# A change to a kernel

A Trainium2 kernel in raw Bass. Each change is traced through the code before it is run; then its result is given, and at the end why.

## The inputs

The reference program's inputs, by name, type and shape:

~~~text
x: float32 [4, 512, 128]
ctx_1024: float32 [4, 32, 128]
mask_BxSxS2_bf1: bool [4, 512, 32]
mask_BxS2_bf1: bool [4, 32]
mask_BxS2_ff1: float32 [4, 32]
L0_xattn_qkv_w: float32 [384, 128]
L0_xattn_qkv_b: float32 [384]
L0_xattn_sa_out_w: float32 [128, 128]
L0_xattn_sa_out_b: float32 [128]
L0_xattn_in_proj_w: float32 [384, 128]
L0_xattn_in_proj_b: float32 [384]
L0_xattn_mha_out_w: float32 [128, 128]
L0_xattn_mha_out_b: float32 [128]
L0_xattn_lin1_w: float32 [512, 128]
L0_xattn_lin1_b: float32 [512]
L0_xattn_lin2_w: float32 [128, 512]
L0_xattn_lin2_b: float32 [128]
L0_xattn_ln1_g: float32 [128]
L0_xattn_ln1_b: float32 [128]
L0_xattn_ln2_g: float32 [128]
L0_xattn_ln2_b: float32 [128]
L0_xattn_ln3_g: float32 [128]
L0_xattn_ln3_b: float32 [128]
L0_ffn_w_switch: float32 [128, 8]
L0_ffn_b_switch: float32 [8]
L0_ffn_w1: float32 [8, 128, 512]
L0_ffn_b1: float32 [8, 512]
L0_ffn_w2: float32 [8, 512, 128]
L0_ffn_b2: float32 [8, 128]
L1_xattn_Wq: float32 [128, 128]
L1_xattn_Wkv: float32 [128, 256]
L1_xattn_Wo: float32 [128, 128]
L1_ffn_slot_query: float32 [1, 16, 128]
L1_ffn_d_Wq: float32 [128, 128]
L1_ffn_d_Wk: float32 [128, 128]
L1_ffn_d_Wv: float32 [128, 128]
L1_ffn_d_Wo: float32 [128, 128]
L1_ffn_d_bq: float32 [128]
L1_ffn_d_bk: float32 [128]
L1_ffn_d_bv: float32 [128]
L1_ffn_d_bo: float32 [128]
L1_ffn_c_Wq: float32 [128, 128]
L1_ffn_c_Wk: float32 [128, 128]
L1_ffn_c_Wv: float32 [128, 128]
L1_ffn_c_Wo: float32 [128, 128]
L1_ffn_c_bq: float32 [128]
L1_ffn_c_bk: float32 [128]
L1_ffn_c_bv: float32 [128]
L1_ffn_c_bo: float32 [128]
L1_ffn_e_ln_g: float32 [16, 128]
L1_ffn_e_ln_b: float32 [16, 128]
L1_ffn_e_W1: float32 [16, 128, 512]
L1_ffn_e_b1: float32 [16, 512]
L1_ffn_e_Wg: float32 [16, 128, 512]
L1_ffn_e_bg: float32 [16, 512]
L1_ffn_e_W2: float32 [16, 512, 128]
L1_ffn_e_b2: float32 [16, 128]
L2_xattn_Wq: float32 [64, 128]
L2_xattn_Wk: float32 [64, 128]
L2_xattn_Wv: float32 [64, 128]
L2_xattn_Wout: float32 [128, 64]
L2_ffn_w_g: float32 [128, 8]
L2_ffn_c_fc: float32 [8, 128, 512]
L2_ffn_c_proj: float32 [8, 512, 128]
L3_xattn_wq: float32 [128, 128]
L3_xattn_bq: float32 [128]
L3_xattn_wk: float32 [128, 128]
L3_xattn_bk: float32 [128]
L3_xattn_wv: float32 [128, 128]
L3_xattn_bv: float32 [128]
L3_xattn_wo: float32 [128, 128]
L3_xattn_bo: float32 [128]
L3_ffn_router_w: float32 [8, 128]
L3_ffn_w1: float32 [8, 128, 256]
L3_ffn_b1: float32 [8, 256]
L3_ffn_w2: float32 [8, 256, 128]
L3_ffn_b2: float32 [8, 128]
~~~

## The kernel

This version passes the check below. Parts that the changes do not touch are left out, as marked.

~~~python
from contextlib import ExitStack
import numpy as np
import concourse.bass as bass
from concourse import mybir
ALU = mybir.AluOpType
ACT = mybir.ActivationFunctionType
AX = mybir.AxisListType
F32 = mybir.dt.float32
BF16 = mybir.dt.bfloat16
F32R = mybir.dt.float32r
U8 = mybir.dt.uint8
U32 = mybir.dt.uint32
P = 128
B = 4
S = 512
D = 128
NK = 32
C = S // P
E = 8
# ... lines 20 to 22 left out
CAP0 = int(0.5 * B * S / E)
CAP2 = int(2 * 1.25 * B * S / E)
# ... lines 25 to 55 left out
SEQ0 = [("fuse",), ("stats", None, "x", "only"), ("turn", "in", D, None, None), ("out", "L0so"),
# ... lines 57 to 60 left out
        ("stats", "out", "r"), ("scale", "x3"), ("gain",), ("stats", "x3", "x", "also"),
        ("turn", "x", D, None, None), ("router", "wr0"),
        ("count", "m0"), ("invert",)]
SEQ1 = [("stats", "m0", "x", "only"), ("turn", "x", D, None, None), *folded("L1"),
        ("stats", "out2", "x"), ("scale", "xn"), ("turn", "xn", D, None, "CB"), ("project", "Dk"), ("values",),
        ("dscore", 0), ("dscore", 1), ("dnorm",), ("dturn",), ("daverage",)]
SEQ2 = [*attention("CB"), ("out", "CBo"),
        ("stats", "out", "x", "only"), ("turn", "x", D, None, None), *folded("L2"),
        ("stats", "out2", "x", "also"), ("turn", "x", D, None, None), ("router", "wr2"), ("count", "m2"), ("place", "m2"), ("turn", "xs", D, None, None)]
CHOICE = SEQ2.index(("router", "wr2"))
SEQ3 = [("sum",), ("stats", "m2", "x"), ("scale", "xn"), ("turn", "xn", D, None, "L3"), ("project", "L3q"), *attention("L3"),
        ("out", "L3o"), ("stats", "out", "x"), ("scale", "xn"), ("turn", "xn", D, None, None), ("router", "wr3"), ("gap",), ("first",)]
AHEAD = 2 * B
LEAD = 6
BUSY_TURN = (4, 5, 5, 4)
NORM_X3 = 4
# ... lines 77 to 83 stand in the diff
LAST_TURN = sum(q[0] == "turn" for q in SEQ0 + SEQ1 + SEQ2 + SEQ3) - 1
TURNS_TO_SLOTS = sum(q[0] == "turn" for q in SEQ0 + SEQ1)
ALL_TURNS = [q[1] for q in SEQ0 + SEQ1 + SEQ2 + SEQ3 if q[0] == "turn"]
MIX_TURN = {q[3:]: i for i, q in enumerate(ALL_TURNS) if q.startswith("mix")}
def tiles_of(k):
    return BY_TOKEN[ALL_TURNS[k][3:]] if ALL_TURNS[k].startswith("mix") else tuple(range(B))
def told(k):
    return sum(q not in ("x", "xs", "in") for q in ALL_TURNS[:k])
def turns(k, t):
    return sum(len(tiles_of(i)) for i in range(k)) + sum(i <= t for i in tiles_of(k))
def wavefront(make, seq, late=None, rising=None):
    stages = [make[name](*how) if name in make else None for name, *how in seq]
    for step in range(len(stages) + B - 1):
        order = list(reversed(range(B)))
        if late and 0 <= step - B + 1 < len(seq) and seq[step - B + 1][0] == late:
            order = order[1:] + order[:1]
# ... lines 100 to 148 left out
def constants():
# ... lines 150 to 157 left out
    out[:, slice(*CON_AT["tokid"])] = 2 * S * (np.arange(B * C) // C) + 2 * C * p[:, None] + np.arange(B * C) % C
# ... lines 159 to 177 left out
def build(nc, ins, out):
    ctx = ExitStack()
    with ctx:
# ... lines 181 to 191 left out
        xnR = under("xnR", [P, B, S])
        xn = sb("xn", [P, B * C, D])
        xTR = under("xTR", [P, B, S])
        xT = sb("xT", [P, B, S])
        qTR = under("qTR", [P, B, S])
        qT = sb("qT", [P, B, S])
        bigR = under("bigR", [P, 4, B, S])
        rank_hot = under("rank_hot", [P, B * C, P], BF16)
        big = sb("big", [P, 4, B, S])
# ... lines 201 to 230 left out
        kr = under("kr", [P, NL0])
        kr_w = sb("kr_w", [P, NL0])
# ... lines 233 to 245 left out
        rz = sb("rz", [P, S])
        ring_flat = ring[:, :, :].rearrange("p a b -> p (a b)")
        w3 = moe_w[:, 0:E // 2, :].rearrange("p a (c n) -> p (a c) n", c=2)
        w1_high = {"m2": ring_r[:, :, :].rearrange("p a b -> p (a b)")[:, 0:E * 512].rearrange("p (e n) -> p e n", e=E),
                   "m3": moe_r[:, E // 2:E // 2 + E // 4, :].rearrange("p a (c n) -> p (a c) n", c=4)}
        w1_low = {"m2": moe_r[:, :, 0:512],
# ... lines 252 to 264 left out
        kf_t = xT[:, 0, 0:2 * B * NK]
# ... lines 266 to 284 left out
        have = sb("have", [P, 2 * B * C])
# ... lines 286 to 322 left out
        row_d = nc.dram_tensor("row0", (B * S, D), F32, kind="Internal").ap()
        tok_d = {"m2": nc.dram_tensor("tok2", (E * CAP2, D + 1), F32, kind="Internal").ap()}
        res_d = {"m0": nc.dram_tensor("res0", (B * S, D), F32, kind="Internal").ap(),
                 "m2": nc.dram_tensor("res2", (2 * B * S, D), F32, kind="Internal").ap()}
# ... lines 327 to 335 left out
        ld_m2 = sem("ld_m2")
# ... lines 337 to 344 left out
        gy_mm, gy_sb = sem("gy_mm"), sem("gy_sb")
# ... lines 346 to 374 left out
        x_high, x_low, low_ready = sem("x_high"), sem("x_low"), sem("low_ready")
        o_var, o_rstd = sem("o_var"), sem("o_rstd")
        slot_mm, slot_rows, slot_zero, e_h, e_silu, ey_use = (
            sem(n) for n in ("slot_mm", "slot_rows", "slot_zero", "e_h", "e_silu", "ey_use"))
        def W(name):
            return sq[:, slice(*SQ_AT[name])]
        def V(name, i=0, n=None):
            lo, hi = COL_AT[name]
            return col[:, lo + i:lo + i + (n or 1)]
        def ROW(name):
            return row[:, slice(*ROW_AT[name])]
        def K(name):
            return con[:, slice(*CON_AT[name])]
        ident = K("ident")
        choosers = sq[:, SQ_AT["wr0"][0]:SQ_AT["wr2"][1]]
        def bc(ap, shape, axes):
# ... lines 391 to 398 stand in the diff
                "L2": vr[0:64, :, :].rearrange("p b (c k) -> p b c k", c=C)}
        keys_in = V("ctxT", 0, B * NK)
        block = ctx.enter_context(nc.Block())
        def by_expert(ap):
            return ap.rearrange("p (k m) -> p k m", m=QT)[:, :, 0:P].rearrange("p k (j c) -> p k j c", c=32)[:, :, :, 0:B]
        def slot_cols(ap, order):
            return ap.rearrange(f"p (j k b) -> p {order}", j=4, b=B)
        def slot_unit(j):
            i, at = j // 3 % SLOT_BUFS, slice(512 * (j % 3), 512 * (j % 3) + 512)
            if i < RING:
                return ring[:, i, at]
            if i < 2 * RING:
                return moe_w[:, :, :].rearrange("p a b -> p (a b)")[:, 1536 * (i - RING):1536 * (i - RING + 1)][:, at]
            if i == 2 * RING:
                return kv[:, at]
            return kr_w[:, at] if j % 3 < 2 else rz[:, :]
        EY_ALL = 2 * SE // 3 + QK
        PLACED = {"m0": dict(cap=CAP0, eg=2, ranks=1, whole=0), "m2": dict(cap=CAP2, eg=1, ranks=2, whole=1)}
        for a in PLACED.values():
            a["nb"] = a["cap"] // P
            a["n"] = E - a["whole"]
            a["steps"] = a["cap"] // P
            a["groups"] = a["n"] // a["eg"]
# ... lines 422 to 427 stand in the diff
            return big[:, 2:4, t, :].rearrange("p g (c n) -> p g c n", c=C)[:, :, c, :]
        def moe_load(sp, name, w, F, done):
            for e in range(E):
                sp.dma_start(w[:, e, 0:F], ins[name + "w1"][e]).then_inc(done, 16)
                sp.dma_start(w[:, e, F:2 * F].rearrange("p (c n) -> p c n", n=D),
                             ins[name + "w2"][e].rearrange("(c p) n -> p c n", p=P)).then_inc(done, 16)
        whole_low = kr[:, :].rearrange("p (a n) -> p a n", a=2)
        whole_y = xn
        def diagonal(j):
            if j < 24:
                return ring_flat[:, E * 512 + B * D + P * j:E * 512 + B * D + P * (j + 1)]
            return kr_w[:, S + P * (j - 24):S + P * (j - 23)] if j < 28 else rz[:, P * (j - 28):P * (j - 27)]
        def stores(name, experts):
            before = 0 if name == "m0" else 16 * PLACED["m0"]["nb"] * E // 2
            return before + 16 * PLACED[name]["nb"] * experts
        @block.sync
        def _(sp):
            for t in range(B):
                sp.dma_start(x[:, C * t:C * t + C, :], ins["x"][t].rearrange("(c p) d -> p c d", p=P)).then_inc(ld_x[t], 16)
            sp.dma_start(row[:, 0:ROW_1], ins["row"][:, 0:ROW_1].to_broadcast([P, ROW_1])).then_inc(ld_r0, 16)
            sp.dma_start(sq[:, SQ_AT["L0q"][0]:SQ_AT["L0o"][1]], ins["sq"][:, SQ_AT["L0q"][0]:SQ_AT["L0o"][1]]).then_inc(ld_w, 16)
            sp.dma_start(row[:, ROW_1:], ins["row"][:, ROW_1:].to_broadcast([P, ROW_N - ROW_1])).then_inc(ld_r, 16)
            sp.dma_start(neg_in, ins["neg"]).then_inc(ld_r, 16)
            sp.dma_start(sq[:, SQ_AT["L0o"][1]:], ins["sq"][:, SQ_AT["L0o"][1]:]).then_inc(ld_w2, 16)
            sp.dma_start(wout2[:, :], ins["wout2"]).then_inc(ld_w2, 16)
            moe_load(sp, "m0", moe_w, 512, ld_m0)
            sp.wait_ge(zeroed, 1)
            for name, a in PLACED.items():
                nb = E * a["nb"]
                if name == "m2":
                    sp.dma_start(tok_d[name].rearrange("(p b) d -> p b d", b=nb), bc(zero[:, :], [P, nb, D + 1], [1])).then_inc(cleared, 16)
# ... lines 459 to 478 left out
            def rows_away():
                for t in range(B):
                    sp.wait_ge(tok_act, 4 * ROW_SCALE + t + 1)
                    sp.dma_start(row_d[t * S:(t + 1) * S, :].rearrange("(c p) d -> p c d", p=P), xn[:, C * t:C * t + C, :]).then_inc(rows_eb_out, 16)
            def placed_traffic(name, k):
                a = PLACED[name]
                g0 = PLACED["m0"]["groups"]
                if name == "m2":
                    sp.wait_ge(sent, SENT)
                for g in range(a["groups"] if name == "m2" else 0):
                    if g >= 2:
                        sp.wait_ge(gT_s, g0 + g - 1)
                    rows = slice((a["whole"] + g) * a["gb"] * P, (a["whole"] + g + 1) * a["gb"] * P)
# ... lines 492 to 495 left out
                for t in range(B):
                    if name == "m0":
                        sp.dma_start(yg0[:, C * t:C * t + C, :], res_d[name][t * S:(t + 1) * S, :].rearrange("(c p) d -> p c d", p=P)).then_inc(back[t], 16)
                    else:
                        sp.dma_start(yg[:, t, :, :, :].rearrange("p k c d -> p (k c) d"),
                                     res_d[name][2 * t * S:2 * (t + 1) * S, :].rearrange("(p a) d -> p a d", p=P)).then_inc(back[t], 16)
            for q in range(RING):
                slot_load(q)
            rows_away()
            placed_traffic("m0", 0)
            for q in range(RING, SLOT_BUFS):
                slot_load(q)
            sp.wait_ge(att_ready, B)
            sp.dma_start(eb1, ins["eb1"]).then_inc(rows_eb_out, 16)
            sp.dma_start(ebg, ins["ebg"]).then_inc(rows_eb_out, 16)
            for q in range(SLOT_BUFS, SE):
                sp.wait_ge(ey_use, q - SLOT_BUFS + 1)
                slot_load(q)
# ... lines 514 to 519 stand in the diff
                sp.dma_start(out[t].rearrange("(c p) d -> p c d", p=P), x[:, C * t:C * t + C, :]).then_inc(rows_eb_out, 16)
            sp.wait_ge(rows_eb_out, EB_IN + 16 * B)
        @block.tensor
        def _(pe):
            mm = nc.tensor.matmul
            n = dict(turn=0, proj=0, smax=0, att=0, blk=0, g=0, h=0, normed=0, after_average=0, mix=0, raw=0)
            source = {"xn": xn, "xs": xs, "x": x, "in": x}
            wq = {"L0q": W("L0q"), "Dk": W("Dk"), "CBq": W("CBq"), "L3q": W("L3q")}
            wout = {"L0so": W("L0v"), "L0o": W("L0o"), "CBo": W("CBo"), "L3o": W("L3o")}
            wr = {k: W(k) for k in ("wr0", "wr2", "wr3")}
            def turn(src, width, affine, fold):
                k = n["turn"]
                n["turn"] += 1
                mixes = src.startswith("mix")
                n["raw"] += src == "x"
                tok, raw_k = told(k), n["raw"]
                normed = None if n["after_average"] or mixes or src in ("x", "in") else n["normed"] - 1
                n["after_average"] = 0
                def stage(t):
# ... lines 539 to 544 left out
                    elif src == "x":
                        pe.wait_ge(sum_ready, 4 * raw_k + t - 3)
                    elif src != "xs":
# ... lines 548 to 559 left out
            def project(name):
# ... lines 561 to 564 left out
                def stage(t):
                    pe.wait_ge(xT_ready, turns(k, t))
                    mm(ps[2 * t + 1][0:width, :], w, xT[:, t, :], start=True, stop=True).then_inc(proj_mm, 1)
                return stage
            def out_tokens(name):
# ... lines 570 to 573 left out
                def stage(t):
# ... lines 575 to 582 left out
                    for c in range(C):
                        last = mm(ps[2 * t + 1][:, cols(c)], xT[0:width, t, cols(c)], w, start=True, stop=True)
                    last.then_inc(out_mm, 1)
                return stage
            def up(f):
                k, blk = n["turn"] - 1, n["blk"]
                n["blk"] += 1
                def stage(t):
# ... lines 591 to 595 left out
                    mm(ps[2 * t + 1 - f % 2][:, :], W("L0l1")[:, cols(f)], xT[:, t, :], start=True, stop=True).then_inc(blk_mm[t], 1)
# ... lines 597 to 687 left out
            def fscore(name):
                k, R = n["turn"] - 1, ATT[name]["R"]
                n["smax"] += 1
                def stage(t):
                    pe.wait_ge(xT_ready, turns(k, t))
                    pe.wait_ge(f_sb, 3)
                    for q in range(C):
                        c = chunk_at(name, q)
                        last = mm(ps[2 * t + 1][:, R * q:R * (q + 1)], xT[:, t, cols(c)], KF[name][:, t, :], start=True, stop=True)
# ... lines 697 to 712 left out
            def router(name):
                k = n["turn"] - 1
                n["normed"] += name in ("wr0", "wr2")
                def stage(t):
# ... lines 717 to 719 left out
                    for c in range(C):
                        last = mm(ps[2 * t + 1][:, c * E:(c + 1) * E], xT[:, t, cols(c)], wr[name], start=True, stop=True)
                    last.then_inc(lg_mm, 1)
                return stage
            def values():
                k = n["turn"] - 1
                def stage(t):
                    pe.wait_ge(xT_ready, turns(k, t))
                    for c in range(C):
                        last = mm(ps[2 * t][:, cols(c)], xT[:, t, cols(c)], W("Dv"), start=True, stop=True)
# ... lines 730 to 762 left out
            def count(name):
                k = 0 if name == "m0" else 1
                def stage(t):
                    pe.wait_ge(oh_ready, 4 * k + t + 1)
                    if name == "m0" and t == 0:
# ... lines 768 to 794 left out
            def keys():
                def stage(t):
                    if t == 0:
                        pe.wait_ge(ld_w, 16)
                        pe.wait_ge(fused, 2)
                        mm(ps[6][:, P:P + 2 * E], rz[:, 0:P], choosers, start=True, stop=True)
# ... lines 801 to 845 left out
                last.then_inc(f_mm, 1)
            def count_second():
                nb = B * C
                for c in range(nb):
                    mm(ps[1][:, 0:(nb + 1) * E], ones[:, :], bc(oh[:, c, :], [P, nb + 1, E], [1]), start=c == 0, stop=False)
                pe.wait_ge(oh_ready, 2 * B + 1)
                o = ps[1][:, E:(nb + 1) * E]
                mm(o, tri[:, :], oh[:, nb:2 * nb, :].rearrange("p a b -> p (a b)"), start=False, stop=False)
                for c in range(nb - 1):
                    last = mm(o[:, (c + 1) * E:], ones[:, :], bc(oh[:, nb + c, :], [P, nb - 1 - c, E], [1]),
                              start=False, stop=c == nb - 2)
                last.then_inc(cum_mm, 1)
            def keep_busy(bank, times):
                for _ in range(times):
                    mm(bank[:, :], ones[:, :], bc(tri[:, :], [P, C, P], [1]), start=True, stop=True)
            def product(o, high, low, x_high_, x_low_):
# ... lines 862 to 868 stand in the diff
                def hidden(t):
                    pe.wait_ge(low_ready, t + 1)
                    for f in range(4):
                        if t >= 1:
                            pe.wait_ge(h_act, n["h"] - 3)
                        product(ps[2 + f][:, :], w1_high["m2"][:, 0, cols(f)], w1_low["m2"][:, 0, cols(f)],
                                qTR[:, t, :], whole_low[:, t % 2, :])
                        n["h"] += 1
# ... lines 877 to 892 stand in the diff
                a = PLACED[name]
                nb, gb, eg, N = a["nb"], a["gb"], a["eg"], a["N"]
                if name == "m2":
                    pe.wait_ge(idx_ready, 2 * B)
                    pe.wait_ge(x_high, 1)
                    count_second()
                if name == "m0":
                    mm(ps[2][:, 0:SLOTS], W("Dq"), V("sqT", 0, SLOTS), start=True, stop=True).then_inc(dq_mm, 1)
                    fold_weights()
                if name == "m2":
                    whole_expert(loaded)
                    pe.wait_ge(idx_ready, 2 * B + 1)
                for att in prepares:
                    prepare(att, keys_in)
                if name == "m2":
                    pe.wait_ge(sent, SENT)
                    keep_busy(ps[7], BUSY // 2 + 2)
                g0, h0 = n["g"], n["h"]
                pe.wait_ge(loaded, 32 * E)
                if name == "m2":
                    pe.wait_ge(split, 8)
                def turn_group(g):
                    if name == "m2":
# ... lines 916 to 920 left out
                    for b in range(gb):
                        last = nc.tensor.transpose(ps[b // 4][:, cols(b % 4)], xg[:, g % 2, b * (D + 1):b * (D + 1) + D] if name == "m2" else xg0[:, g * gb + b, :], ident)
                    last.then_inc(gT_m, 1)
                    n["g"] += 1
                def hidden(i, between=None):
                    g, e = i // eg, i + a["whole"]
                    pe.wait_ge(gT_s, g0 + g + 1)
                    at = (i % eg) * a["cap"]
                    if name == "m0" and i == 0:
                        pe.wait_ge(qblk_ready, 1)
                    for f in range(4):
                        if name == "m0" and i == 0 and f == 3:
                            pe.wait_ge(f_sb, 2)
                        if name == "m2" and i == 0 and f == 2:
                            turn_group(1)
                        for j in range(a["pieces"]):
                            u = n["h"] - h0
                            if u >= 4:
                                pe.wait_ge(h_act, n["h"] - 3)
                            tokens = slice(at + j * N, at + (j + 1) * N)
                            if name == "m2":
                                high, low = w1_high[name][:, e, cols(f)], w1_low[name][:, e, cols(f)]
                                product(ps[2 + u % 4][:, 0:N], high, low, xg_high[:, g % 2, tokens], xg_low[:, g % 2, tokens])
                            else:
                                mm(ps[2 + u % 4][:, 0:N], moe_w[:, e, cols(f)], xgT[:, g % 2, tokens],
                                   start=True, stop=True).then_inc(h_mm, 1)
                            n["h"] += 1
                        if between:
                            between(f)
                    if i % eg == eg - 1 and g + 2 < a["groups"]:
                        turn_group(g + 2)
                    return n["h"]
                def results(i, units, blocks=range(nb)):
                    e = i + a["whole"]
                    pe.wait_ge(h_act, units)
                    for b in blocks:
                        q = i * nb + b
                        if q >= 2 or name == "m2":
                            pe.wait_ge(gy_sb, done0[name] + q - 1)
                        o = ps[6 + q % 2][:, cols(0)]
                        for f in range(4):
                            last = mm(o, hid[:, i % 2, f, cols(b)], moe_w[:, e, 512 + P * f:512 + P * f + P],
                                      start=f == 0, stop=f == 3 and bias is None)
                        if bias is not None:
                            last = mm(o, ident[0:E, e:e + 1].to_broadcast([E, P]), bias[:, :], start=False, stop=True)
                        last.then_inc(gy_mm, 1)
                turn_group(0)
                units = hidden(0)
                if name == "m0":
                    turn_group(1)
                early = a["n"] - 2 if name == "m2" else a["n"]
                for i in range(early):
                    nxt = hidden(i + 1) if i + 1 < a["n"] else None
                    results(i, units)
                    units = nxt
                if name == "m0":
                    fold_values()
                else:
                    between = lambda f: results(early, units, (range(0, 2), range(2, 4), range(4, nb), ())[f])
                    results(early + 1, hidden(early + 1, between))
# ... lines 981 to 995 left out
            def mixture(w, F, loaded, bias):
                FC = F // P
                units = list(mix_units)
                def hidden(i):
                    e, t = divmod(i, B)
                    for f in range(FC):
                        pe.wait_ge(h_act, n["h"] - 5)
                        mix_product(e, t, f, ps[(i * FC + f) % 6][:, :])
                    return n["h"]
                def outputs(i):
# ... lines 1006 to 1008 left out
                    elif i >= 2:
# ... lines 1010 to 1020 left out
                def bias_rows(tiles):
                    pe.wait_ge(gT_sb, 1)
                    for t in tiles:
# ... lines 1024 to 1028 left out
                pe.wait_ge(loaded, 32 * E)
                for i in range(B, LEAD):
                    units.append(hidden(i))
                pe.wait_ge(h_act, units[B - 1])
                for i in range(E * B):
                    if i == B:
                        bias_rows((0, 1))
                        units.append(hidden(i + LEAD))
# ... lines 1037 to 1040 left out
                    if i != B and i + LEAD < E * B:
                        units.append(hidden(i + LEAD))
            def slot_experts():
# ... lines 1044 to 1059 left out
                for i in range(2 * SE):
# ... lines 1061 to 1065 left out
                    elif i % 3 == 2:
# ... lines 1067 to 1073 left out
                for k in range(QK):
                    w = [unit(2 * SE + 4 * k + j) for j in range(4)]
                    for f in range(4):
                        for j in range(4):
                            last = mm(ps[5][quad(j), 0:D], uTm[:, f, quad(4 * k + j)], w[j][:, cols(f)],
                                      start=k == 0 and f == 0, stop=k == QK - 1 and f == 3)
                    last.then_inc(ey_use, 1)
                pe.wait_ge(slot_rows, 5)
                nc.tensor.transpose(ps[7][:, 0:P], orow[:, :], ident).then_inc(slot_mm, 1)
                pe.wait_ge(slot_rows, 6)
                prepare("CB", oT[:, :, :].rearrange("p b s -> p (b s)"))
            wavefront(make, SEQ0)
            placed("m0", 0, ld_m0, b2m0, [])
            pe.wait_ge(gy_st[1], stores("m0", PLACED["m0"]["n"] // 2))
            keep_busy(ps[2], BUSY - 4)
            wavefront(make, SEQ1)
# ... lines 1090 to 1095 stand in the diff
        @block.scalar
        def _(act):
            A = nc.scalar.activation
            n = dict(turn=0, proj=0, blk=0, h=0, moe=0, norm=0, scale=0, smax=0)
            def turn(src, width, affine, fold):
                k = n["turn"]
                n["turn"] += 1
                def stage(t):
                    if t not in tiles_of(k):
                        return
                    act.wait_ge(turned, turns(k, t))
                    if affine:
                        A(xT[:, t, :], ps[2 * t][:, :], ACT.Identity, bias=V("b" + affine), scale=V("g" + affine)).then_inc(xT_ready, 1)
                    elif src == "soft":
                        A(big[:, 0, t, 256:256 + P * width], ps[2 * t][:, 0:P * width], ACT.Identity).then_inc(xT_ready, 1)
                    elif src == "xs":
                        A(xT[:, t, :], ps[2 * t + 1][:, :], ACT.Identity).then_inc(xT_ready, 1)
                        A(qTR[:, t, :], ps[2 * t + 1][:, :], ACT.Identity).then_inc(x_high, 1)
                    else:
                        A(xT[:, t, :], ps[2 * t][:, :], ACT.Identity).then_inc(xT_ready, 1)
# ... lines 1116 to 1189 left out
                    if also and t == B - 1:
                        round_keys("L0")
                return stage
            def router(name):
                return scale({"wr0": "rows", "wr2": "xs"}[name]) if name != "wr3" else None
            def round_keys(name):
                a = ATT[name]
                if name == "CB":
                    for t in range(B):
                        act.wait_ge(kb_ready, B * KV[name] + t + 1)
                        A(KR[name][0:a["PD"], t, :], KB[name][0:a["PD"], t, :], ACT.Identity).then_inc(kr_ready, 1)
                    return
                act.wait_ge(kb_ready, B * KV[name] + B)
                A(KR[name][0:a["PD"], :, :], KB[name][0:a["PD"], :, :], ACT.Identity).then_inc(kr_ready, B)
            make = dict(stats=stats, scale=scale, turn=turn, project=project, prob=prob, up=up, dscore=dscore, dturn=dturn, score=counted, fscore=counted, fsoft=fsoft, router=router)
            def chances():
# ... lines 1206 to 1214 stand in the diff
                        A(hid[:, t % 2, f, 0:S], ps[2 + f][:, :], fn).then_inc(h_act, 1)
                        n["h"] += 1
            def placed(name, k, fn, bias):
                a = PLACED[name]
                for i in range(a["n"]):
                    e = i + a["whole"]
                    if name == "m2" and i == 2:
                        round_keys("L3")
                    if i >= 2 or name == "m2":
                        act.wait_ge(gy_mm, done0[name] + (a["steps"] * (i - 1) if i else -1))
                    for f in range(4):
                        for j in range(a["pieces"]):
                            u = n["h"] - units0[name]
                            act.wait_ge(h_mm, n["h"] + 1)
                            A(hid[:, i % 2, f, j * a["N"]:(j + 1) * a["N"]], ps[2 + u % 4][:, 0:a["N"]], fn,
                              bias=V(bias, e * 4 + f) if bias else 0.0).then_inc(h_act, 1)
                            n["h"] += 1
            def mix_unit(e, t, f):
                act.wait_ge(h_mm, n["h"] + 1)
                bank = ps[2 * t + f] if e == 0 else ps[(2 * (e * B + t) + f) % 6]
                A(big[:, 2 * (e % 2) + f, t, :], bank[:, :], ACT.Gelu, bias=V("m3b1", 2 * e + f)).then_inc(h_act, 1)
# ... lines 1236 to 1255 left out
            A(early[:, :], half[:, 0:1], ACT.Identity)
            act.wait_ge(ld_vo, 16)
            A(xT[:, 0, 0:D], W("L0v"), ACT.Identity, scale=-1.0 / D, accum_out=gs[:, 0:1]).then_inc(vo_centred, 1)
            act.wait_ge(vo_centred, 1)
            A(W("L0v"), W("L0v"), ACT.Identity, bias=gs[:, 0:1]).then_inc(vo_centred, 1)
            act.wait_ge(ld_c, 32)
            wavefront(make, SEQ0)
            placed("m0", 0, ACT.Relu, "m0b1")
            wavefront(make, SEQ1)
            queries = project("CBq")
            for t in range(B):
                queries(t)
            act.wait_ge(e_h, 1)
            A(eu, uu, ACT.Silu).then_inc(e_silu, 1)
            act.wait_ge(e_h, 2)
            A(eg, gg, ACT.Silu).then_inc(e_silu, 1)
# ... lines 1272 to 1279 stand in the diff
        @block.vector
        def _(dve):
            v = nc.vector
            n = dict(chain=0, out=0, smax=0, att=0, lg=0, norm=0, fold=0, two=0, mix=0, soft=0, raw=0)
            nb = B * C
            def link(i):
                n["chain"] += 1
                i.then_inc(dve_chain, 1)
                dve.wait_ge(dve_chain, n["chain"])
            def chunks(t):
                return slice(C * t, C * t + C)
            def stats(added, dst, raw=None, also=None):
                n["norm"] += 1
                n["raw"] += bool(raw and added)
                fold, out_k, raw_k = n["fold"], n["out"], n["raw"]
                if added in ("out", "out2", "m2"):
                    n["out"] += 1
                d = r if dst == "r" else x
                def stage(t):
# ... lines 1299 to 1320 left out
                    elif added == "out2":
# ... lines 1322 to 1326 left out
                    elif added == "x3":
# ... lines 1328 to 1331 left out
                    elif added == "m2":
                        dve.wait_ge(out_mm, 4 * out_k + t + 1)
                        link(v.tensor_tensor(x[:, tt, :], x[:, tt, :], ps[2 * t][:, :].rearrange("p (c d) -> p c d", c=C), ALU.add))
                    elif added:
# ... lines 1336 to 1405 left out
            def mix(name):
# ... lines 1407 to 1424 left out
                def stage(t):
# ... lines 1426 to 1431 left out
                    link(v.reciprocal(rz[:, :], ps[2 * t + 1][:, :]))
                    dve.wait_ge(av_mm, 4 * att + t + 1)
                    v.tensor_tensor(xT[:, t, :], ps[2 * t][:, :], rz[:, :], ALU.mult).then_inc(tok_ready, 1)
                return stage
            def router(name):
                k, norm = n["lg"], n["norm"]
                n["lg"] += 1
                def stage(t):
# ... lines 1440 to 1446 left out
                    elif name == "wr3":
# ... lines 1448 to 1499 left out
            def count(name):
                k = 0 if name == "m0" else 1
                def stage(t):
                    dve.wait_ge(cum_mm, 4 * k + t + 1)
                    counted = ps[2 * t][:, 0:C * E].rearrange("p (c e) -> p c e", e=E)
                    if name == "m2":
# ... lines 1506 to 1522 left out
            def prepared(name):
# ... lines 1524 to 1531 left out
                o, i_ = kts[0:a["PD"], 0:B * a["nk"]], ps[kb_][0:a["PD"], 0:B * a["nk"]]
                b = {"L0": "L0bk", "L3": "L3bk", "CB": "CBbk"}.get(name)
                if b:
                    v.tensor_scalar(o, i_, V(b), None, ALU.add).then_inc(k_sb, 1)
                else:
                    v.tensor_copy(o, i_).then_inc(k_sb, 1)
                dve.wait_ge(v_mm, k + 1)
                RB, PD = a["RB"], a["PD"]
                o = vr[0:RB, :, 0:PD]
                i_ = ps[vb_][0:RB, 0:B * PD].rearrange("p (b d) -> p b d", b=B)
                b = {"L0": "L0mvb", "L3": "L3vb", "CB": "CBvb"}.get(name)
                if b:
                    v.tensor_tensor(o, i_, bc(ROW(b)[0:RB, :], [RB, B, PD], [1]), ALU.add).then_inc(v_sb, 1)
                else:
                    v.tensor_copy(o, i_).then_inc(v_sb, 1)
            def out(name):
                if name != "L0so":
                    return None
                def stage(t):
                    if t == 0:
                        dve.wait_ge(fuse_mm, 1)
                        v.tensor_scalar(rz[:, 0:P], ident, -1.0 / D, None, ALU.add)
# ... lines 1554 to 1605 left out
            def set_masks():
                dve.wait_ge(ld_s, 16 * (6 + 4))
                for i_ in range(2):
                    v.tensor_scalar(madd_t[:, :, 2 * i_:2 * i_ + 2, :],
                                    mask_tok[:, :, :].rearrange("p (t j i) k -> p t i j k", j=2, i=2)[:, :, i_, :, :], -1.0, BIG, ALU.add, ALU.mult)
                v.tensor_scalar(madd2[:, :, :], mask2[:, :, :], -1.0, BIG, ALU.add, ALU.mult)
                v.tensor_scalar(m3c[:, :], mask3c[:, :], -1.0, 1e4, ALU.add, ALU.mult)
                v.tensor_copy(row0_r[:, :], ident[:, 0:1])
                v.tensor_scalar(m3r[:, :, :], mask3[:, :, :], -1.0, 1e4 / ATT["L3"]["scale"], ALU.add, ALU.mult).then_inc(set_up, 1)
            def second_largest(normed=True):
                v.scalar_tensor_tensor(out=lg2[:, :, :], in0=oh[:, 0:nb, :], scalar=-BIG, in1=lg[:, :, :],
                                       op0=ALU.mult, op1=ALU.add)
                i = v.tensor_tensor(ga[:, :, :], lg[:, :, :], bc(gm[:, :], [P, nb, E], [2]), ALU.subtract)
                n["two"] += 1
                if normed:
                    i.then_inc(gate_e, 1)
                else:
                    link(i)
            def whole_low_of(t):
                dve.wait_ge(x_high, t + 1)
                if t >= 2:
# ... lines 1627 to 1633 stand in the diff
                nb_, gb_, eg = a["nb"], a["gb"], a["eg"]
                g0 = 0 if name == "m0" else PLACED["m0"]["groups"]
                def group(g):
                    dve.wait_ge(gT_m, g0 + g + 1)
                    if g >= 2:
                        dve.wait_ge(h_mm, units0[name] + 4 * a["pieces"] * eg * (g - 1))
                    for j in range(0, gb_, 4):
                        m = min(4, gb_ - j)
                        piece = slice(j * P, (j + m) * P)
                        if name == "m2":
                            link(v.tensor_copy(xg_high[:, g % 2, piece], ps[j // 4][:, 0:m * P]))
                            v.tensor_tensor(xg_low[:, g % 2, piece], ps[j // 4][:, 0:m * P], xg_high[:, g % 2, piece].bitcast(F32),
                                            ALU.subtract)
                        else:
                            i = v.tensor_copy(xgT[:, g % 2, piece], ps[j // 4][:, 0:m * P])
                    if name == "m2":
                        number = xg[:, g % 2, 0:gb_ * (D + 1)].rearrange("p (b d) -> p b d", d=D + 1)[:, :, D]
                        at = 40 + (a["whole"] + g) * gb_
                        link(v.tensor_scalar(dest_f[:, g % 2, :], K("pos"), first_n[:, g + 1:g + 2], float(C), ALU.is_ge, ALU.mult))
                        i = v.tensor_tensor(dest[:, at:at + gb_], dest_f[:, g % 2, :], number, ALU.add)
                    i.then_inc(gT_s, 1)
                group(0)
                group(1)
                for i_ in range(a["n"]):
                    g = i_ // eg
# ... lines 1659 to 1665 stand in the diff
                            i = v.tensor_scalar(diagonal(j), ident, wgt[:, j:j + 1], None, ALU.mult)
                        link(i)
                    if name == "m0":
                        for c in range(2 * i_, 2 * i_ + 2):
                            i = v.scalar_tensor_tensor(out=x[:, c, :], in0=xn[:, c, :], scalar=drop[:, c:c + 1], in1=x[:, c, :],
                                                       op0=ALU.mult, op1=ALU.add)
                        link(i)
                    if i_ >= 2 or k:
                        dve.wait_ge(gy_st[i_ % 2], stores(name, i_ // 2))
                    for b in range(nb_):
                        q = i_ * nb_ + b
                        dve.wait_ge(gy_mm, done0[name] + q + 1)
                        v.tensor_copy(ysb[:, i_ % 2, cols(b)], ps[6 + q % 2][:, cols(0)]).then_inc(gy_sb, 1)
            def fetched(name, t):
                dve.wait_ge(back[t], 16)
                tt = chunks(t)
# ... lines 1682 to 1709 left out
            evacuate("m0", 0)
# ... lines 1711 to 1751 left out
            link(v.tensor_tensor(lg2[:, :, :], oh[:, 0:nb, :], oh[:, nb:2 * nb, :], ALU.add))
            whole_low_of(0)
            whole_low_of(1)
            dve.wait_ge(gate_ep, 1)
            dve.wait_ge(cum_mm, 2 * B + 1)
            v.tensor_copy(first_n[:, :], ps[1][:, 0:E])
            places(ps[1][:, E:(nb + 1) * E].rearrange("p (c e) -> p c e", e=E), slice(nb, 2 * nb), CAP2, "base2")
            link(v.tensor_tensor(lg2[:, :, :], lg2[:, :, :], ga[:, :, :], ALU.mult))
            link(v.tensor_reduce(gs[:, :], lg2[:, :, :], AX.X, ALU.add))
            link(v.reciprocal(gs[:, :], gs[:, :]))
            link(v.tensor_tensor(lg2[:, :, :], lg2[:, :, :], bc(gs[:, :], [P, nb, E], [2]), ALU.mult))
            for k in range(2):
                kk = slice(nb * k, nb * (k + 1))
                link(v.tensor_tensor(gb[:, kk, :], gb[:, kk, :], lg2[:, :, :], ALU.mult))
            link(v.tensor_reduce(wgt[:, :], gb[:, :, :], AX.X, ALU.add))
            link(v.tensor_tensor(have[:, 0:nb], gb[:, 0:nb, 0], gb[:, nb:2 * nb, 0], ALU.add))
# ... lines 1768 to 1777 stand in the diff
            first_largest(lg[:, :, :], oh[:, 0:nb, :], slice(0, nb))
            dve.wait_ge(oh_ready, 2 * B + 2)
            second_largest()
            dve.wait_ge(gate_e, n["two"])
            first_largest(lg2[:, :, :], oh[:, nb:2 * nb, :], slice(0, nb))
            dve.wait_ge(oh_ready, 2 * B + 3)
            link(v.tensor_tensor(lg2[:, :, :], oh[:, 0:nb, :], oh[:, nb:2 * nb, :], ALU.add))
            dve.wait_ge(gate_ep, 2)
            link(v.tensor_reduce(gs[:, :], ga[:, :, :], AX.X, ALU.add))
            link(v.reciprocal(gs[:, :], gs[:, :]))
            link(v.tensor_tensor(ga[:, :, :], ga[:, :, :], bc(gs[:, :], [P, nb, E], [2]), ALU.mult))
            link(v.tensor_tensor(lg2[:, :, :], lg2[:, :, :], ga[:, :, :], ALU.mult))
            link(v.tensor_reduce(gs[:, :], lg2[:, :, :], AX.X, ALU.add))
            link(v.tensor_scalar(gs[:, :], gs[:, :], 1e-9, None, ALU.add))
            link(v.reciprocal(gs[:, :], gs[:, :]))
            v.tensor_tensor(gate[:, :, :], lg2[:, :, :], bc(gs[:, :], [P, nb, E], [2]), ALU.mult).then_inc(gate_ready, 1)
# ... lines 1794 to 1799 left out
        def _(pool):
# ... lines 1801 to 1804 left out
            def link(i):
                n["chain"] += 1
                i.then_inc(pool_chain, 1)
                pool.wait_ge(pool_chain, n["chain"])
# ... lines 1809 to 1866 left out
            def maxima(name):
                if name not in ("CB", "L3"):
                    return None
                mix, w, width, loaded = ("m2", moe_w, 512, ld_m2) if name == "CB" else ("m3", w3, 256, ld_m3)
                def stage(t):
                    if t == 0:
                        pool.wait_ge(loaded, 32 * E)
# ... lines 1874 to 1881 left out
            def fscore(name):
                if name != "L2":
                    return None
                return lambda t: split_expert("m2", moe_w, 512, E // 2 + t)
            def router(name):
# ... lines 1887 to 1889 left out
                def stage(t):
                    pool.wait_ge(x_high, B + t + 1)
                    g_.tensor_tensor(xnR[:, t, :], xT[:, t, :], qTR[:, t, :].bitcast(F32), ALU.subtract).then_inc(x_low, 1)
                return stage
            def count(name):
# ... lines 1895 to 1900 left out
                return stage if name == "m0" else place(name)
            def gather():
                pool.wait_ge(rows_ready, 1)
                pool.wait_ge(rows_eb_out, 16 * B)
                for e in range(E):
                    g_.indirect_dma_start(out=xg0[:, e, :], out_offset=None, in_=row_d,
                                          in_offset=bass.IndirectOffsetOnAxis(ap=rows_at[:, e:e + 1], axis=0), bounds_check=B * S - 1,
# ... lines 1908 to 1910 left out
            def send(name, j):
                g_.indirect_dma_start(out=tok_d[name], out_offset=bass.IndirectOffsetOnAxis(ap=to_slot[:, j:j + 1], axis=0),
                                      in_=xs[:, j % (B * C), :], in_offset=None, bounds_check=E * PLACED[name]["cap"] - 1,
                                      oob_is_err=False).then_inc(sent, 16)
            def place(name):
                k = 0 if name == "m0" else 1
                xs_scaled = n["scale"] - 1
                if name == "m0":
# ... lines 1919 to 1973 left out
            def deliver(name, seen):
                a = PLACED[name]
                for i in range(a["n"]):
                    for b in range(a["nb"]):
                        pool.wait_ge(gy_sb, done0[name] + i * a["nb"] + b + 1)
                        at = (40 if seen else 0) + (i + a["whole"]) * a["nb"] + b
                        g_.indirect_dma_start(out=res_d[name], out_offset=bass.IndirectOffsetOnAxis(ap=dest[:, at:at + 1], axis=0),
                                              in_=ysb[:, i % 2, cols(b)], in_offset=None, bounds_check=a["ranks"] * B * S - 1,
# ... lines 1982 to 1991 left out
            deliver("m0", 0)
# ... lines 1993 to 2006 left out
            for j in range(B * C, 2 * B * C):
                send("m2", j)
            pool.wait_ge(sent, SENT)
            by_heads("L3")
            deliver("m2", 1)
            wavefront(make, SEQ3)
def kernel(**inputs):
# ... lines 2014 to 2073 left out
    out = nc.dram_tensor("out_x", (B, S, D), F32, kind="ExternalOutput").ap()
    build(nc, ins, out)
    got = _run(nc, [arrays], core_ids=[0])
    return got.results[0]["out_x"]
~~~

## The check

Each version is built for the chip and then run in the instruction-level simulator with its race detector on. The run must end, and the outputs must be finite and agree with the reference within bounds. A version can fail by a data race, a semaphore race, a deadlock, NaN or inf, wrong values, a read of memory that it has not written, or a refusal by the build. The simulator fills memory that was never written with NaN and refuses most reads of bytes that still belong to an earlier tile.

## Change 1, to the kernel above

~~~diff
--- before.py
+++ after.py
@@ -77,7 +77,7 @@
 X3_SCALE = [q[:2] for q in SEQ0 if q[0] == "scale"].index(("scale", "x3"))
 ACT_SHARE = 2
 BUSY = 14
-BUSY_RETURN = 40
+BUSY_RETURN = 8
 EB_IN = 16 * (B + 2)
 SENT = 16 * (2 * B * C + 2)
 ROW_SCALE = sum(q[0] == "scale" for q in SEQ0)
@@ -391,8 +391,8 @@
             for i in axes:
                 ap = ap.unsqueeze(i)
             return ap.to_broadcast(shape)
-        units0 = {"m0": 0, "whole": 4 * E, "m2": 4 * E + C * B}
-        done0 = {"m0": 0, "whole": E, "m2": E + B}
+        units0 = {"m0": 0, "whole": 4 * E, "m2": 4 * E + C * (B - 1)}
+        done0 = {"m0": 0, "whole": E, "m2": E + B - 1}
         cols = lambda c: slice(P * c, P * c + P)
         KV = {"L0": 0, "CB": 1, "L3": 2}
         vf_t = {"L1": rep[:, :, :].rearrange("p b (c h k) -> p b c h k", c=2, h=2),
@@ -422,6 +422,7 @@
             a["gb"] = a["nb"] * a["eg"]
             a["pieces"] = 1 if a["cap"] <= 512 else 2
             a["N"] = a["cap"] // a["pieces"]
+        done0["last"] = done0["m2"] + PLACED["m2"]["n"] * PLACED["m2"]["nb"]
         def soft(name, t):
             return big[:, 0, t, 0:C * ATT[name]["R"]].rearrange("p (c h k) -> p c h k", c=C, h=ATT[name]["H"])
         def probs_T(t, c):
@@ -514,6 +515,7 @@
             sp.wait_ge(ey_use, EY_ALL)
             moe_load(sp, "m2", moe_w, 512, ld_m2)
             placed_traffic("m2", 1)
+            sp.wait_ge(gy_mm, done0["last"] + 1)
             moe_load(sp, "m3", w3, 256, ld_m3)
             for t in range(B):
                 sp.wait_ge(y_used, E * B + t + 1)
@@ -862,7 +864,7 @@
                 mm(o, high, x_high_, start=True, stop=False)
                 mm(o, high, x_low_, start=False, stop=False)
                 mm(o, low, x_high_, start=False, stop=True).then_inc(h_mm, 1)
-            def whole_expert(loaded):
+            def whole_expert(loaded, late=False):
                 pe.wait_ge(loaded, 32 * E)
                 pe.wait_ge(split, 8)
                 pe.wait_ge(x_high, B)
@@ -877,16 +879,21 @@
                     return n["h"]
                 def results(t, units):
                     pe.wait_ge(h_act, units)
-                    if t >= 2:
+                    if t == B - 1:
+                        pe.wait_ge(gy_sb, done0["last"] - 1)
+                    elif t >= 2:
                         pe.wait_ge(gy_sb, done0["whole"] + t - 1)
                     for c in range(C):
                         for f in range(4):
                             last = mm(ps[6 + t % 2][:, cols(c)], hid[:, t % 2, f, cols(c)], moe_w[:, 0, 512 + P * f:512 + P * f + P],
                                       start=f == 0, stop=f == 3)
                     last.then_inc(gy_mm, 1)
+                if late:
+                    results(B - 1, hidden(B - 1))
+                    return
                 units = hidden(0)
-                for t in range(B):
-                    nxt = hidden(t + 1) if t + 1 < B else None
+                for t in range(B - 1):
+                    nxt = hidden(t + 1) if t + 2 < B else None
                     results(t, units)
                     units = nxt
             def placed(name, k, loaded, bias, prepares):
@@ -1090,6 +1097,7 @@
             slot_experts()
             wavefront(make, SEQ2, None, CHOICE)
             placed("m2", 1, ld_m2, None, ["L3"])
+            whole_expert(ld_m2, True)
             keep_busy(ps[2], BUSY_RETURN)
             wavefront(make, SEQ3)
             mixture(w3, 256, ld_m3, b2_blocks)
@@ -1206,9 +1214,11 @@
                 act.wait_ge(gate_e, n["moe"] + 1)
                 A(ga[:, :, :], ga[:, :, :], ACT.Exp).then_inc(gate_ep, 1)
                 n["moe"] += 1
-            def whole_expert(fn):
-                for t in range(B):
-                    if t >= 2:
+            def whole_expert(fn, tiles):
+                for t in tiles:
+                    if t == B - 1:
+                        act.wait_ge(gy_mm, done0["last"] - PLACED["m2"]["nb"])
+                    elif t >= 2:
                         act.wait_ge(gy_mm, done0["whole"] + t - 1)
                     for f in range(4):
                         act.wait_ge(h_mm, n["h"] + 1)
@@ -1272,8 +1282,9 @@
             round_keys("CB")
             wavefront(make, SEQ2, None, CHOICE)
             chances()
-            whole_expert(ACT.Gelu)
+            whole_expert(ACT.Gelu, range(B - 1))
             placed("m2", 1, ACT.Gelu, None)
+            whole_expert(ACT.Gelu, (B - 1,))
             wavefront(make, SEQ3)
             chances()
             mixture()
@@ -1627,7 +1638,7 @@
                     dve.wait_ge(h_mm, units0["whole"] + C * (t - 1))
                 v.tensor_tensor(whole_low[:, t % 2, :], xT[:, t, :], qTR[:, t, :].bitcast(F32), ALU.subtract).then_inc(low_ready, 1)
             def whole_out(t):
-                dve.wait_ge(gy_mm, done0["whole"] + t + 1)
+                dve.wait_ge(gy_mm, done0["last"] + 1 if t == B - 1 else done0["whole"] + t + 1)
                 v.tensor_copy(whole_y[:, chunks(t), :], ps[6 + t % 2][:, :].rearrange("p (c d) -> p c d", c=C)).then_inc(gy_sb, 1)
             def evacuate(name, k):
                 a = PLACED[name]
@@ -1659,7 +1670,7 @@
                     if i_ % eg == eg - 1 and g + 2 < a["groups"]:
                         group(g + 2)
                     if name == "m2":
-                        for c in range(nb * i_ // a["n"], nb * (i_ + 1) // a["n"]):
+                        for c in range((nb - C) * i_ // a["n"], (nb - C) * (i_ + 1) // a["n"]):
                             i = v.scalar_tensor_tensor(out=x[:, c, :], in0=whole_y[:, c, :], scalar=have[:, c:c + 1], in1=x[:, c, :],
                                                        op0=ALU.mult, op1=ALU.add)
                         for j in range(2 * nb * i_ // a["n"], 2 * nb * (i_ + 1) // a["n"]):
@@ -1768,10 +1779,16 @@
             whole_low_of(2)
             whole_out(0)
             whole_low_of(3)
-            for t in range(1, B):
+            for t in range(1, B - 1):
                 whole_out(t)
             prepared("L3")
             evacuate("m2", 1)
+            whole_out(B - 1)
+            dve.wait_ge(gy_sb, done0["last"] + 1)
+            for c in range(nb - C, nb):
+                i = v.scalar_tensor_tensor(out=x[:, c, :], in0=whole_y[:, c, :], scalar=have[:, c:c + 1], in1=x[:, c, :],
+                                           op0=ALU.mult, op1=ALU.add)
+            link(i)
             v.tensor_tensor(b2_blocks, bc(b2m3[:, :], [P, C, D], [1]), bc(K("chunk"), [P, C, D], [2]), ALU.mult)
             wavefront(make, SEQ3, "mix")
             dve.wait_ge(lg_read, B)
~~~

### Trace

1. The diff, hunk by hunk.
   - `BUSY_RETURN` goes from 40 to 8, giving fewer dummy matmuls on `ps[2]`.
   - `units0["m2"]` becomes 4E + C(B-1), and `done0["m2"]` becomes E+B-1.
   - `done0["last"]` is new.
   - SP gets a wait on `gy_mm` before the m3 load into `w3` (`moe_w[:, 0:4]`).
   - The PE `whole_expert` is split. Tiles 0..2 stay early. Tile 3 moves behind `placed("m2")` and uses `ps[2..5]`, `ps[7]`, `hid[:, 1]`, `whole_low[:, 1]` and `qTR[:, 3]`.
   - ACT's `whole_expert` takes a tile list, with tile 3 after `placed`.
   - DVE `whole_out(3)` moves behind `evacuate("m2", 1)`. The `x` update covers chunks 0..11 inside `evacuate` and 12..15 after it.

2. Constants. CAP2 = 640, so m2 has nb = 5, eg = 1, n = 7, gb = 5, pieces = 2, N = 320. CAP0 = 128, so m0 has nb = 1, n = 8. `units0` is m0 0, whole 32, m2 44. `done0` is m0 0, whole 8, m2 11, last 11 + 35 = 46. The assignment follows the loop that sets `n` and `nb`, so both keys exist.

3. Do the counts add up? `gy_mm` gets 8 from m0, 3 from tiles 0..2 (11), 35 from m2 (46) and 1 from tile 3 (47). `gy_sb` follows the same sequence. `h_mm` and `h_act` get 32, then 12 (44), then 7·4·2 = 56 (100), then 4 (104). PE, ACT and DVE visit the phases in the same order, so the new bases match `n["h"]`.

4. Can the late tile hang? PE `hidden(3)` waits `low_ready >= 4`, met by `whole_low_of(3)` before `evacuate`. It then waits `h_act >= 97..100`, met by the m2 activations. ACT waits `gy_mm >= 46 - 5 = 41`, which is the end of expert index 5. PE `results(3)` waits `h_act >= 104` and `gy_sb >= 45`, both produced before it is needed. DVE waits `gy_mm >= 47` after 46 copies. SP waits 47 only after `placed_traffic("m2", 1)` has issued its work. No cycle appears.

5. PSUM in the late tile. The last m2 units u = 52..55 use banks 2..5. `hidden(3)` with f = 0 waits `h_act >= 97`, so unit 96 in bank 2 has been read, and likewise up to f = 3. `results(3)` writes all of `ps[7]`. The last user there is q = 33, whose copy makes `gy_sb` 11 + 34 = 45, exactly the wait. `keep_busy(ps[2], 8)` follows `h_act >= 104`, so ACT has left bank 2.

6. `hid[:, 1]`. m2 index 5 is the last with i % 2 = 1. ACT's wait for 41 covers all its result matmuls (11 + 30). Index 6 uses `hid[:, 0]`. That overwrite is ordered.

7. Weights. Tile 3 reads `moe_w[:, 0, 512:]`, and the m3 load overwrites `moe_w`. SP's wait for `gy_mm >= 47` comes after tile 3's last matmul, and PE matmuls complete in program order, as the Trainium skill states in its TensorE page. `w1_high["m2"][:, 0]` is in `ring_r` flat 0..511, while `diagonal(j)` for j < 24 starts at `E * 512 + B * D`, beyond it.

8. Does `whole_low[:, 1, :]` survive until the late tile? It is `kr[:, :].rearrange("p (a n) -> p a n", a=2)`. Each half receives `xT[:, t, :]`, 512 columns, so NL0 = 1024 and half 1 is columns 512..1023. The allocations read `kr = under("kr", [P, NL0])` then `kr_w = sb("kr_w", [P, NL0])`, in the same pattern as `xTR`/`xT` and `qTR`/`qT`. The last pair likely shares bytes. The helper body is left out, but the pattern makes `kr` and `kr_w` one buffer.

9. Who writes `kr_w` in between? `diagonal(j)` for j in 24..27 returns `kr_w[:, S + P * (j - 24):S + P * (j - 23)]`, columns 512..1023. That is exactly `whole_low[:, 1, :]`. In `evacuate`, DVE writes `diagonal(j)` for j in `range(32 * i_ // 7, 32 * (i_ + 1) // 7)`:
   - i_ = 0: 0..3.
   - i_ = 3: 13..17.
   - i_ = 5: 22..26.
   - i_ = 6: 27..31.

   By i_ = 6 all four 128-column pieces are overwritten with `ident * wgt[:, j]`.

10. Was this protected before? The old tile 3 ran in `whole_expert` before `placed`'s groups. The old `whole_out(3)` waited for its `gy_mm` before `evacuate`, so the half was dead. Now `low_ready` reached 4 before `evacuate`, and nothing rewrites the half afterwards.

11. Is the clash a race or an ordered overwrite? PE `results` for m2 index 6 with q = 34 waits `gy_sb >= 11 + 33 = 44`. That requires copies of i_ = 6, which DVE issues after `link(i)` on the last diagonals of i_ = 6. The diagonals of i_ = 5 are covered by earlier links. PE then runs `hidden(3)`. The read is thus ordered after the writes on every schedule: no race here, but certainly wrong bytes.

12. Effect. In `product`, `mm(o, high, x_low_, ...)` should add the small residual of tile 3's tokens. It instead adds W1_high times a diagonal matrix of `wgt[:, 24 + c]`. For token p of chunk c, hidden row h gains W1[p, h] · wgt, finite and of the order of a whole input element rather than a rounding residual. The Gelu and second matmul carry this into `whole_y[:, 12:16]`, and `x` takes it times `have[:, c]`. Tokens of tile 3 routed to expert 0 come out wrong. All values stay finite.

13. Remaining places. `whole_out(3)` writes xn chunks 12..15, then `dve.wait_ge(gy_sb, 47)` orders the reads, and the last `link` orders the updates of `x`. In `evacuate`, 12·i_/7 runs over chunks 0..11, all produced by `whole_out(0..2)`. ACT's `round_keys("L3")` at i = 2 writes `KR["L3"]`, whose location is left out. Whether `qTR[:, 3]` is reused by `by_heads("L3")` is also in left-out lines. `whole_low_of(3)` waits `h_mm >= 40`, tile 1 done, which still holds.

14. Weighing. Semaphore totals, banks 2..7, `hid` and the m3 load all hold. The certain fault is the overwrite of `whole_low[:, 1, :]` by diagonals 24..27 before the late tile reads it. It is ordered by `gy_sb`, so a race report on that buffer is unlikely. A race on an unseen buffer is only possible. The forecast is finite but wrong output in the last batch tile.

Verdict before the run: it gives wrong values (chance of passing: 6 in 100).

### Result

The version read memory that it had not written, or went out of bounds.

~~~text
RuntimeError: Attempt to read data for sbuf tensor kr (id: 38) accessed memory that's potentially conflicting with
  - kr_w (line 182, 
~~~

## Trying a fix

Steps 8 and 9 found this fault. The cut message's `kr` is the late read of `whole_low[:, 1, :]`; its `kr_w` is diagonals 24..27. Repair must delay these four until tile 3's matmuls end, then order PE's likely use in `("sum",)` after them; no free buffer is printed.

~~~diff
--- before.py
+++ after.py
@@ -1100,4 +1100,5 @@
             whole_expert(ld_m2, True)
             keep_busy(ps[2], BUSY_RETURN)
+            pe.wait_ge(gy_sb, done0["last"] + 1)
             wavefront(make, SEQ3)
             mixture(w3, 256, ld_m3, b2_blocks)
@@ -1675,5 +1676,6 @@
                                                        op0=ALU.mult, op1=ALU.add)
                         for j in range(2 * nb * i_ // a["n"], 2 * nb * (i_ + 1) // a["n"]):
-                            i = v.tensor_scalar(diagonal(j), ident, wgt[:, j:j + 1], None, ALU.mult)
+                            if not 24 <= j < 28:
+                                i = v.tensor_scalar(diagonal(j), ident, wgt[:, j:j + 1], None, ALU.mult)
                         link(i)
                     if name == "m0":
@@ -1784,4 +1786,8 @@
             prepared("L3")
             evacuate("m2", 1)
+            dve.wait_ge(gy_mm, done0["last"] + 1)
+            for j in range(24, 28):
+                i = v.tensor_scalar(diagonal(j), ident, wgt[:, j:j + 1], None, ALU.mult)
+            link(i)
             whole_out(B - 1)
             dve.wait_ge(gy_sb, done0["last"] + 1)
~~~

`gy_mm` at 47 follows every late read of `kr`, so the four diagonals then overwrite dead bytes. Their `link` precedes the copy that brings `gy_sb` to 47, and PE waits for that before `SEQ3`. No semaphore total changes, and PE's wait closes no cycle because tile 3's matmuls are already issued. The remaining risk is a second overlap, such as `yg` or the L3 keys with `qTR`, `hid` or the weights, in lines left out. A pass is likelier than not. Chance of passing: 66 in 100.

The patched version passed the check.

The run confirms that delaying diagonals 24..27 until `gy_mm` reaches 47 cures the fault; the patched version was not run on a chip. The added `gy_sb` wait rests on a guess at the left-out `("sum",)` and was not tested alone. It gives up any overlap of PE's `SEQ3` with the late copy. "Repair must delay these four" is too strong: keeping tile 3's residual in another buffer would also do, if one is free; `xT[:, 3, :]` is a printed candidate, with some uses left out. "No semaphore total changes" is false: the added `link(i)` raises `dve_chain` by one, which is harmless to `link` because it waits for its own running count `n["chain"]`.

## Why change 1 failed

The rule is inferred from the check's text and the message: in most reads, bytes last written under one tensor's name may not be read under another's. The passing kernel held the same diagonal line, but PE finished tile 3 before `placed`'s groups, and `whole_out(3)` waited for its `gy_mm` before `evacuate`.

A chip would be harmed, by the code: scaled identity blocks replace the residual, giving finite wrong values for tile 3 (not run).

The trace in hindsight. Steps 8 to 11 reached the cause, and their counts stand. The false step is 14. It took step 12, which tells what a chip would compute, for the outcome of the check and forecast "finite but wrong output", assuming that the simulator would hand the matmul whatever lies there.

The check says that it "refuses most reads of bytes that still belong to an earlier tile". Step 8 had already named two tensors on the same bytes. By the printed code, the second matmul of the first late `product` is the first read after the overwrite, and its refusal stops the run before any output exists.

To carry over. When a change moves a read later past code that reuses its bytes, or moves such code ahead of the read, list every write through each overlaid name in between. If the last writer used another tensor's name and is ordered before the read, forecast the simulator's refused read, as for most such reads, before any wrong value.
